# A change to a kernel

A Trainium2 kernel in raw Bass. Each change is traced through the code before it is run; then its result is given, and at the end why.

## The inputs

From the reference program:

~~~python
kernel_name = 'mk_macaron_d2_jaxref_r8_782ae7'
~~~

The reference program's inputs, by name, type and shape:

~~~text
L0_attn_hidden_states: float32 [1, 1024, 256]
L0_attn_Wq: float32 [256, 256]
L0_attn_Wk: float32 [256, 256]
L0_attn_Wv: float32 [256, 256]
L0_attn_Wo: float32 [256, 256]
L0_attn_learnable_bias: float32 [32, 128]
L0_attn_softmax_offset: float32 [32]
L0_ffn_gate_cp: float32 [2033]
L0_ffn_up_cp: float32 [2033]
L0_ffn_down_cp: float32 [2033]
L1_attn_w_q: float32 [256, 2048]
L1_attn_w_kv: float32 [256, 1024]
L1_attn_w_dense: float32 [2048, 256]
L1_ffn_w_gate_up: float32 [2048, 256]
L1_ffn_w_proj: float32 [256, 1024]
~~~

## The kernel

This version passes the check below. Parts that the changes do not touch are left out, as marked.

~~~python
from contextlib import ExitStack
import numpy as np
import concourse.bass as bass
from concourse import mybir
F32 = mybir.dt.float32
F32R = mybir.dt.float32r
BF16 = mybir.dt.bfloat16
F16 = mybir.dt.float16
U8 = mybir.dt.uint8
U32 = mybir.dt.uint32
ALU = mybir.AluOpType
ACT = mybir.ActivationFunctionType
AX_X = mybir.AxisListType.X
P = 128
S = 1024
D = 256
TB = S // P
KT = D // P
HALF = 512
INTER = 1024
MT = INTER // P
LN_EPS = 1e-5
RMS_EPS = float(np.finfo(np.float32).eps)
BIG = float(2.0 ** 100)
# ... lines 25 to 30 left out
ROWS = 96
# ... lines 32 to 38 left out
NW = INTER * D
NCHUNK = NW // P
SEG_ROWS = 32
def spline_grid():
# ... lines 43 to 46 left out
    in_next = i.reshape(NCHUNK, P) > first[:, None]
    assert (i.reshape(NCHUNK, P) - first[:, None]).max() == 1
    return first, f0, in_next
def round12(a):
    b = np.asarray(a, np.float32).view(np.uint32).astype(np.uint64)
    return ((b + 0x7FF + ((b >> 12) & 1)) & 0xFFFFF000).astype(np.uint32).view(np.float32)
def shape_constants():
# ... lines 54 to 56 left out
    g = np.zeros((2, 4, 4, NCHUNK))
# ... lines 58 to 63 left out
    gtab = np.tile(g.reshape(SEG_ROWS, NCHUNK), (3, 1)).astype(np.float32)
    u = np.arange(P) * ((NCTRL - 1.0) / (NW - 1.0))
    basis = np.zeros((2, SEG_ROWS, P), np.float32)
# ... lines 67 to 71 left out
    lo = round12(basis - hi)
    btab = np.concatenate([hi, hi, lo], axis=1).transpose(1, 0, 2).reshape(ROWS, 2 * P).copy()
    mask = in_next.T.astype(np.uint8)
    mask_in = mask.reshape(P, INTER, KT).transpose(0, 2, 1).reshape(P, NCHUNK)
    mask_dn = mask.reshape(P, D, MT).transpose(0, 2, 1).reshape(P, NCHUNK)
# ... lines 77 to 86 left out
    causal = np.where(np.arange(P)[:, None] >= np.arange(P)[None, :], 0.0, -BIG).astype(np.float32)
    mask_in, mask_dn = (np.ascontiguousarray(v).view(np.uint32) for v in (mask_in, mask_dn))
    return {"c_gtab": gtab, "c_btab": btab, "c_mask_in": mask_in, "c_mask_dn": mask_dn,
            "c_rope": rope, "c_ident": ident, "c_causal": causal}
def control_rows():
    first, _, _ = spline_grid()
    row = np.arange(SEG_ROWS)
# ... lines 94 to 97 left out
def build(nc, a):
    ctx = ExitStack()
    with ctx:
        def sem(name):
            return ctx.enter_context(nc.semaphore(name))
        class Zone:
            def __init__(self, at):
                self.at = at
            def __call__(self, name, shape, dt):
                n = 1
                for d in shape[1:]:
                    n *= d
                t = nc.alloc_sbuf_tensor_at(name, shape, dt, offset=self.at)
                self.at += -(-n * element_bytes(dt) // 32) * 32
                return t
        with ExitStack() as named:
            bank = [named.enter_context(nc.psum_tensor(f"bank{i}", [P, HALF], F32))[:, :] for i in range(8)]
        pair = [ctx.enter_context(nc.psum_tensor(f"pair{i}", [P, 2 * HALF], F32)) for i in range(2)]
        keep = Zone(16512)
        X = keep("X", [P, TB, D], F32)
        xn = keep("xn", [P, TB, D], F32)
        ln_zone = keep.at
        lnH = keep("lnH", [P, KT, S], F32R)
        lnL = keep("lnL", [P, KT, S], F32R)
# ... lines 122 to 133 left out
        zone_a = keep.at
        za = Zone(zone_a)
        W0 = za("W0", [P, 3, 2, KT * INTER], F32R)
        zone_z = za.at
        za = Zone(zone_a)
        WQ1 = za("WQ1", [P, 2, KT, H1 * DH], F32R)
        WKV1 = za("WKV1", [P, 2, KT, 2 * GR * DH], F32R)
        assert za.at <= zone_z
        z = Zone(zone_z)
        WGU1 = z("WGU1", [P, KT, 2 * INTER], F32R)
        WD1 = z("WD1", [P, MT, D], F32R)
        WO1 = z("WO1", [P, 2, H1, D], F32R)
        zone_f = z.at
        z = Zone(zone_f)
        NHR = 3
        sil = z("sil", [P, 2, HALF], F32)
        hf = z("hf", [P, 2, HALF], F32)
# ... lines 151 to 156 stand in the diff
        QN = 1024
        QC = QN // QG
        q_raw = z("q_raw", [P, 2, QN], F32)
        q_w = z("q_w", [P, 2, QN], BF16)
        q_abs = z("q_abs", [P, QN], BF16)
        q_hi = z("q_hi", [P, QN], BF16)
        q_lo = z("q_lo", [P, QN], BF16)
        q_keep = z("q_keep", [P, 6, QN], BF16)
        q_sum = z("q_sum", [P, QC], F32)
        q_s = z("q_s", [P, QC], BF16)
        q_t = z("q_t", [P, 2, QC], F32)
        assert z.at <= 229344, z.at
        z = Zone(zone_q)
        w_raw = z("w_raw", [P, 2, 2048], F32)
# ... lines 171 to 178 stand in the diff
        btabR = z("btabR", [ROWS, 2 * P], F32R)
        mask_in = z("mask_in", [P, NCHUNK // 4], U32)
# ... lines 181 to 187 stand in the diff
        V32 = z("V32", [P, 2, TB, GH, 32], F32)
        QX = z("QX", [P, TB, GH, ROWS], BF16)
        KX = z("KX", [P, TB, GH, ROWS], BF16)
        KT2 = z("KT2", [P, 2, GH, S], BF16)
        stripS = z("stripS", [P, 2, HALF], F32)
        stripT = z("stripT", [P, 2, GH, 2 * P], F32)
        M3 = z("M3", [P, TB, GH, 3], BF16)
        MT3 = z("MT3", [3 * GH, S], BF16)
        oS = z("oS", [P, S], F32)
# ... lines 197 to 202 left out
        WOA = z("WOA", [P, 2, KT, D], F32R)
        zone_pt = z.at
        PT = z("PT", [P, 2, GH, S], F32)
        assert z.at <= 229344, z.at
        z = Zone(zone_pt)
        rope = z("rope", [P, TB, 2, 2, D0], F32)
        WA = z("WA", [P, 2, KT, 3 * D], F32R)
        t1 = z("t1", [P, 2, 2, H0, D0], F32)
        t2 = z("t2", [P, 2, 2, H0, D0], F32)
        assert z.at <= 229344, z.at
        z = Zone(ln_zone)
        QT2 = z("QT2", [P, 2, GH, S], BF16)
        assert z.at <= ln_zone + 16384
        wa_raw = Zone(zone_z)("wa_raw", [P, KT, 4 * D], F32)
        z = Zone(zone_f)
        KH1 = z("KH1", [P, 2, GR, S], F16)
        VH1 = z("VH1", [P, 2, TB, GR * DH], F16)
        QH1 = z("QH1", [P, 2, 2, S], F16)
        P1 = z("P1", [P, 2, S], F32)
        PT1 = z("PT1", [P, 3, 2, S], F16)
        C1 = z("C1", [P, 2, DH], F32)
        CT1 = z("CT1", [P, 2, S], F32R)
        mx1 = z("mx1", [P, 2], F32)
        nm1 = z("nm1", [P, 2], F32)
        den1 = z("den1", [P, 2], F32)
# ... lines 228 to 238 stand in the diff
                     "w1_lo k_mm k_hi k_lo qp qp_hi qp_lo sc sc_mx sc_nm sc_exp tp tp_hi tp_lo pv1 rec_ c1 ct ct_hi ct_lo "
                     "dn dn_acc fin_tr out").split():
            s[name] = sem(name)
        w0_in = [sem(f"w0_in{i}") for i in range(3)]
        xh_in = [sem(f"xh_in{i}") for i in range(2)]
        strip_s = [sem(f"strip_s{i}") for i in range(2)]
        strip_t = [sem(f"strip_t{i}") for i in range(2)]
        quant_in = [sem(f"quant_in{i}") for i in range(2)]
        raw_in = [sem(f"raw_in{i}") for i in range(2)]
# ... lines 248 to 253 stand in the diff
            j0 = max(0, (ib + 1) * P - HALF)
            TILES1.append((ib, 0, j0, (ib + 1) * P - j0))
            for c, j in enumerate(range(0, j0, HALF)):
                TILES1.append((ib, c + 1, j, min(HALF, j0 - j)))
        N1 = len(TILES1)
        def look1_bank(i1):
            n = 5 if i1 < GH * N1 else 2
            return i1 % n, n
        def tiles2(jb):
# ... lines 263 to 272 left out
        def turn(g, slot):
            kind, d, h = TURNS.get(slot, (None, -NG, 0))
# ... lines 275 to 310 left out
        def quant_parts(t):
            n, steps = 2 * 6, 2 * MT - 1
# ... lines 313 to 325 left out
        for n in range(-1, STEPS + 1):
            if q_at(n) is not None:
# ... lines 328 to 340 left out
        block = ctx.enter_context(nc.Block())
        @block.sync
        def _(sp):
            xv = a["hidden"][0].rearrange("(t p) d -> p t d", p=P)
            sp.dma_start(ident, a["c_ident"]).then_inc(s["cst_in"], 16)
            sp.dma_start(causal[:, :], a["c_causal"]).then_inc(s["cst_in"], 16)
            for i in range(2):
                sp.dma_start(X[:, 4 * i:4 * i + 4, :], xv[:, 4 * i:4 * i + 4, :]).then_inc(xh_in[i], 16)
            sp.dma_start(btab[:, :], a["c_btab"]).then_inc(s["sp_gt"], 16)
# ... lines 350 to 363 stand in the diff
            off = a["off"]
            sp.dma_start(offb[:, :], bass.AP(off.tensor, off.offset, [[0, P], [1, H0]])).then_inc(s["off_in"], 16)
            def strip_first(v):
                if v >= 2:
                    sp.wait_ge(s["s1_max"], N1 * (v - 1))
                sp.dma_start(stripS[:, v % 2, HALF - 2 * P:HALF], a["band_rows"][v]).then_inc(strip_s[v % 2], 16)
            def strips_second(g):
                if g >= 2:
                    sp.wait_ge(s["s2_band"], NBAND * (g - 1))
                sp.dma_start(stripT[:, g % 2, :, :], a["band_cols"][GH * g:GH * (g + 1)].rearrange("h p c -> p h c")).then_inc(strip_t[g % 2], 16)
            def maxima_rows(g):
                sp.wait_ge(s["tq_ev"], count_tq(("m", g, 0)))
                if g == 0:
                    sp.wait_ge(s["pool_cst"], 11)
                if g >= 2:
                    sp.wait_ge(s["q_zero"], GH * (g - 1))
                for h in range(GH):
                    sp.dma_start(QT2[ROWS:ROWS + 3, g % 2, h, :], MT3[3 * h:3 * h + 3, :]).then_inc(s["m_in"], 16)
# ... lines 382 to 390 left out
            sp.wait_ge(s["x_new"], 2 * TB)
            for c in range(6):
                if c >= 2:
                    sp.wait_ge(s["q_round"], c - 1)
                if c < 4:
                    src = a["w_gu"][4 * P * c:4 * P * (c + 1), :].rearrange("(b p) d -> p b d", p=P)
                    sp.dma_start(q_raw[:, c % 2, :].rearrange("p (b d) -> p b d", b=4), src).then_inc(quant_in[c % 2], 16)
                else:
                    sp.dma_start(q_raw[:, c % 2, :], a["w_pj"][P * (c - 4):P * (c - 3), :]).then_inc(quant_in[c % 2], 16)
            sp.wait_ge(s["x_new"], 3 * TB)
            for c in range(5):
                if c >= 2:
                    sp.wait_ge(s["w1_lo"], c - 1)
# ... lines 404 to 410 left out
                sp.dma_start(dst, src).then_inc(raw_in[c % 2], 16)
            ov = a["out"][0].rearrange("(t p) d -> p t d", p=P)
            for tb in range(TB):
                sp.wait_ge(s["x_new"], 5 * TB + tb + 1)
                sp.dma_start(ov[:, tb, :], X[:, tb, :]).then_inc(s["out"], 16)
            sp.wait_ge(s["out"], 16 * TB)
        @block.gpsimd
        def _(pool):
            pool.memset(mhalf[:, :], -0.5).then_inc(s["pool_cst"], 1)
            pool.memset(ones[:, :], 1.0).then_inc(s["pool_cst"], 1)
            pool.wait_ge(s["pool_cst"], 2)
# ... lines 422 to 425 left out
            def squares(g):
                for t in range(2 * MT):
                    pool.wait_ge(s["sq"], 2 * MT * g + t + 1)
                    cols = sqa[:, HALF * (t // MT):HALF * (t // MT + 1)]
                    if t % MT == 0:
                        pool.tensor_scalar(cols, sq[:, t % 2, :], 1.0, 0.0, ALU.mult, ALU.add).then_inc(s["sqa"], 1)
                    else:
                        pool.wait_ge(s["sqa"], 2 * MT * g + t)
                        pool.tensor_tensor(cols, cols, sq[:, t % 2, :], ALU.add).then_inc(s["sqa"], 1)
# ... lines 435 to 440 stand in the diff
            pool.memset(MX[:, :, :, :, :], LOWEST).then_inc(s["pool_cst"], 1)
            pool.memset(stripS[:, :, 0:HALF - 2 * P], 0.0).then_inc(s["pool_cst"], 1)
            pool.memset(QX[:, :, :, :], 0.0).then_inc(s["pool_cst"], 1)
            pool.memset(KX[:, :, :, :], 0.0).then_inc(s["pool_cst"], 1)
            pool.wait_ge(s["pool_cst"], 7)
            pool.memset(KT2[ROWS:P, :, :, :], 1.0).then_inc(s["pool_cst"], 1)
            pool.wait_ge(s["v_mm"], TB)
            pool.memset(QT2[ROWS:P, :, :, :], 0.0).then_inc(s["pool_cst"], 1)
            pool.wait_ge(s["pool_cst"], 9)
            for par in range(2):
                pool.memset(V32[:, par, :, :, D0:D0 + 1], 1.0).then_inc(s["pool_cst"], 1)
            pool.wait_ge(s["v9"], TB)
            pool.wait_ge(s["pool_cst"], 11)
            for g in range(NG):
                if g >= 2:
                    pool.wait_ge(s["vst"], g)
                    for h in range(GH):
# ... lines 458 to 460 left out
                        pool.memset(QT2[ROWS:P, g % 2, h, :], 0.0).then_inc(s["q_zero"], 1)
                    pool.wait_ge(s["q_zero"], GH * (g - 1))
                    pool.wait_ge(s["pv"], TB * (g - 1))
                pool.tensor_scalar(V32[:, g % 2, :, :, 0:D0], V9[:, :, GH * g:GH * (g + 1), :], 1.0, 0.0, ALU.mult, ALU.add).then_inc(s["vst"], 1)
            norm(2)
            norm(3)
            squares(0)
            norm(4)
            norm(5)
            squares(1)
        @block.scalar
# ... lines 472 to 488 stand in the diff
                    copy(lnH[:, b % 2, HALF * (b // 2):HALF * (b // 2 + 1)], bank[b]).then_inc(s["ln_hi"], 1)
            def ffn(f, side=None):
                base, g = 2 * MT * f, f - 2
                def finish(tc):
                    act.wait_ge(s["down"], base + MT * (tc + 1))
                    for hh in range(2):
                        copy(OT[:, hh, HALF * tc:HALF * (tc + 1)], bank[2 * tc + hh]).then_inc(s["ot"], 1)
                for t in range(2 * MT + 1):
                    if t < 2 * MT:
                        act.wait_ge(s["gate"], base + t + 1)
# ... lines 499 to 504 stand in the diff
                        if base + u >= NHR:
                            act.wait_ge(s["down"], base + u - NHR + 1)
                        copy(hH[:, (base + u) % NHR, :], hf[:, u % 2, :]).then_inc(s["hhi"], 1)
                        if g >= 0:
# ... lines 509 to 514 stand in the diff
                        side(t)
                finish(1)
            def attention_weights():
                act.wait_ge(s["x_new"], TB)
                act.wait_ge(s["wa_in"], 16)
                copy(WA[:, 0, :, :], wa_raw[:, :, 0:3 * D]).then_inc(s["wa_hi"], 1)
                copy(WOA[:, 0, :, :], wa_raw[:, :, 3 * D:4 * D]).then_inc(s["wa_hi"], 1)
            def qkv():
                for tb in range(TB):
                    act.wait_ge(s["v_mm"], tb + 1)
                    copy(V9[:, tb, :, :].rearrange("p h d -> p (h d)"), bank[2 + tb % 2][:, 0:D]).then_inc(s["v9"], 1)
                    act.wait_ge(s["rt2"], tb + 1)
                    copy(QKP[:, tb, :, :, 0:D0], t1[:, tb % 2, :, :, :]).then_inc(s["p_hi"], 1)
                    act.wait_ge(s["p_r1"], tb + 1)
                    copy(QKP[:, tb, :, :, D0:2 * D0], t2[:, tb % 2, :, :, :]).then_inc(s["p_mid"], 1)
            tqb = bank[5].bitcast(BF16)
            def empty_tq(use):
                kind, g, h = use
                act.wait_ge(s["tq"], count_tq(use))
                if kind == "m":
                    if g:
                        act.wait_ge(s["m_in"], 16 * GH * g)
                    copy(MT3[:, :], tqb[0:3 * GH, :]).then_inc(s["tq_ev"], 1)
                else:
                    copy((KT2 if kind == "k" else QT2)[0:ROWS, g % 2, h, :], tqb[0:ROWS, :]).then_inc(s["tq_ev"], 1)
# ... lines 540 to 572 left out
            def outputs(g):
# ... lines 574 to 576 left out
                for b in range(2):
                    copy(oS[:, HALF * b:HALF * (b + 1)], bank[6 + b]).then_inc(s["acc_ev"], 1)
            def round_chunk(c):
# ... lines 580 to 582 left out
                copy(q_w[:, c % 2, :], q_raw[:, c % 2, :]).then_inc(s["q_round"], 1)
# ... lines 584 to 587 left out
            def quant_out(c):
                act.wait_ge(s["q_tr"], c + 1)
                src = bank[4 + c % 2].bitcast(BF16)
                if c < 4:
                    copy(WGU1[:, :, 4 * P * c:4 * P * (c + 1)], src.rearrange("p (k n) -> p k n", k=2)).then_inc(s["q_ev"], 1)
                else:
                    copy(WD1[:, :, P * (c - 4):P * (c - 3)], src.rearrange("p (k n) -> p k n", k=8)).then_inc(s["q_ev"], 1)
            def grouped():
                for t in range(16):
                    act.wait_ge(s["k_mm"], t + 1)
                    dst = KH1[:, 0, t // 2, HALF * (t % 2):HALF * (t % 2 + 1)] if t < 8 else VH1[:, 0, t - 8, :]
                    copy(dst, bank[t % 4]).then_inc(s["k_hi"], 1)
# ... lines 600 to 607 left out
                for n in range(-1, STEPS + 6):
                    if n >= 6 and (n - 6) % 4 == 3:
# ... lines 610 to 613 left out
                        copy(CT1[:, 0, HALF * (q % 2):HALF * (q % 2 + 1)], bank[7]).then_inc(s["ct_hi"], 1)
                    if 2 <= n <= STEPS + 1:
                        m = n - 2
                        for c in range(1 if block_of(m) < 4 else 2):
# ... lines 618 to 622 left out
                            copy(PT1[:, m % 3, 0, HALF * c:HALF * c + P * nb], bank[4 + at_rt[use] % 2][:, 0:P * nb]).then_inc(s["tp_hi"], 1)
# ... lines 624 to 626 left out
                    if h is not None:
                        for c in range(2):
                            act.wait_ge(s["qp"], 2 * h + c + 1)
                            copy(QH1[:, h % 2, 0, HALF * c:HALF * (c + 1)], bank[4 + at_rt[("q", h, c)] % 2]).then_inc(s["qp_hi"], 1)
            transposed(0)
            splines()
# ... lines 633 to 645 left out
            grouped()
            transposed(6)
            ffn(3)
        @block.tensor
        def _(pe):
            def products(out, lhs, rhs, passes, last_kt=KT, first=True, last=True):
                todo = [(k, l, r) for k in range(last_kt) for l, r in passes]
                for i, (k, l, r) in enumerate(todo):
                    ins = pe.matmul(out, lhs(l, k), rhs(r, k), start=first and i == 0, stop=last and i == len(todo) - 1)
# ... lines 655 to 674 stand in the diff
                    for hh in range(2):
                        for b in range(4):
                            ins = pe.transpose(bank[2 * th + hh][:, P * b:P * (b + 1)], xn[:, 4 * th + b, P * hh:P * (hh + 1)], ident)
                        ins.then_inc(s["ln_tr"], 1)
            def norm(n):
                i = TR_OF_SUB[n]
                transposed(i, s["ln_xn"], (TB * n + 4, TB * n + 8))
            def ffn(f):
                n = SUB_OF_FFN[f]
                base, g = 2 * MT * f, f - 2
# ... lines 685 to 690 stand in the diff
                        if f < 2:
                            def lhs(p, k):
                                return W0[:, m, p, INTER * k + P * mt_:INTER * k + P * (mt_ + 1)]
                        else:
                            def lhs(p, k):
                                return WGU1[:, k, INTER * m + P * mt_:INTER * m + P * (mt_ + 1)]
                        products(bank[b + t % 2], lhs, lambda p, k: ln(p, k, HALF * tc, HALF), passes).then_inc(s[name], 1)
# ... lines 698 to 703 stand in the diff
                            w = W0[:, 2, l, D * k + P * hh:D * k + P * (hh + 1)] if f < 2 else WD1[:, k, P * hh:P * (hh + 1)]
                            ins = pe.matmul(bank[2 * tc + hh], w, (hH if p == 0 else hL)[:, r, :],
                                            start=(k == 0 and i == 0), stop=(k == MT - 1 and i == len(passes) - 1))
                    ins.then_inc(s["down"], 1)
                def back(tc):
                    pe.wait_ge(s["ot"], 4 * f + 2 * tc + 2)
                    for b in range(2):
                        for q in range(2):
                            for hh in range(2):
                                tb = 2 * b + q
                                ins = pe.transpose(bank[2 * tc + b][:, D * q + P * hh:D * q + P * (hh + 1)],
# ... lines 715 to 725 stand in the diff
                        back(0)
                if g >= 0:
                    pe.wait_ge(s["sqa"], 2 * MT * (g + 1))
                    pe.wait_ge(s["silu"], base + 2 * MT)
                    for tb in range(TB):
                        ins = pe.matmul(bank[4][:, tb:tb + 1], sqa[:, P * tb:P * (tb + 1)], ones[:, 0:1], start=True, stop=True)
                    ins.then_inc(s["rs"], 1)
                back(1)
            def qkv():
# ... lines 735 to 744 left out
            def stack(use):
                kind, g, h = use
                wait_tq_bank(pe, use)
                for tb in range(TB):
                    src = {"k": KX[:, tb, h, :], "q": QX[:, tb, h, :], "m": M3[:, tb, :, :].rearrange("p h q -> p (h q)")}[kind]
                    ins = pe.transpose(tqb[0:3 * GH if kind == "m" else ROWS, P * tb:P * (tb + 1)], src, identb[:, :])
                ins.then_inc(s["tq"], 1)
            def look1(g, h, k):
                ib, _, j0, nj = TILES1[k]
                i1 = N1 * (GH * g + h) + k
                if k == 0:
                    pe.wait_ge(s["tq_ev"], count_tq(("q", g, h)))
                    if g == 0 and h == 0:
                        pe.wait_ge(s["pool_cst"], 11)
                    if g >= 2:
                        pe.wait_ge(s["q_zero"], GH * (g - 2) + h + 1)
                to, n = look1_bank(i1)
                if i1 >= n:
                    pe.wait_ge(s["s1_max"], i1 - n + 1)
                pe.matmul(bank[to][:, 0:nj], QT2[:, g % 2, h, P * ib:P * (ib + 1)], KT2[:, g % 2, h, j0:j0 + nj],
# ... lines 765 to 861 left out
            def grouped():
# ... lines 863 to 881 left out
                def scores(n):
                    h, ib = n // TB, block_of(n)
                    to = pair[n % 2]
# ... lines 885 to 888 left out
                    for c in range(1 if ib < 4 else 2):
                        nj = min(HALF, P * (ib + 1) - HALF * c)
                        out = to[:, HALF * c:HALF * c + nj]
# ... lines 892 to 894 left out
                    ins = pe.matmul(to[:, P * ib:P * (ib + 1)], identb[:, :], causalb[:, :], start=False, stop=True, skip_group_check=True)
# ... lines 896 to 903 left out
                for n in range(-1, STEPS + 6):
# ... lines 905 to 908 left out
                    if n >= 0 and q_at(n) is not None:
# ... lines 910 to 941 left out
                for b in range(4):
                    for q in range(2):
                        for hh in range(2):
                            tb = 2 * b + q
                            ins = pe.transpose(bank[b][:, D * q + P * hh:D * q + P * (hh + 1)], ACC1[:, hh, P * ORDER.index(tb):P * (ORDER.index(tb) + 1)], ident)
                    ins.then_inc(s["fin_tr"], 1)
            pe.wait_ge(s["cst_in"], 32)
            norm(0)
            splines()
# ... lines 951 to 959 left out
            pe.wait_ge(s["q_ev"], 6)
            ffn(2)
            norm(4)
            grouped()
            norm(5)
            ffn(3)
        @block.vector
        def _(dve):
            def constants():
# ... lines 969 to 1006 stand in the diff
                        dve.wait_ge(xh_in[h], 16)
                    else:
                        dve.wait_ge(s["x_new"], TB * n)
                    for tb in range(4 * h, 4 * h + 4):
                        dve.bn_stats(stats[:, tb, :], X[:, tb, :]).then_inc(s["ln_stats"], 1)
                    for tb in range(4 * h, 4 * h + 4):
                        dve.wait_ge(s["ln_stats"], TB * n + tb + 1)
                        dve.bn_aggr(mv[:, tb, :], stats[:, tb, :]).then_inc(s["ln_aggr"], 1)
                    dve.wait_ge(s["ln_aggr"], TB * n + 4 * h + 4)
                    dve.tensor_scalar(veps[:, 4 * h:4 * h + 4], mv[:, 4 * h:4 * h + 4, 1], LN_EPS, None, ALU.add).then_inc(s["ln_veps"], 1)
                for h in range(2):
# ... lines 1018 to 1023 stand in the diff
                    dve.wait_ge(s["ln_hi"], 4 * i + b + 1)
                    cols = slice(HALF * (b // 2), HALF * (b // 2 + 1))
                    dve.tensor_tensor(lnL[:, b % 2, cols], bank[b], lnH[:, b % 2, cols].bitcast(F32), ALU.subtract).then_inc(s["ln_lo"], 1)
            def ffn(f, side=None):
                n = SUB_OF_FFN[f]
                base, g = 2 * MT * f, f - 2
                def add_back(tb):
                    out = bank[tb // 2][:, D * (tb % 2):D * (tb % 2 + 1)]
                    dve.scalar_tensor_tensor(out=X[:, tb, :], in0=out, scalar=0.5 if g < 0 else rms_r[:, tb:tb + 1], in1=X[:, tb, :],
                                             op0=ALU.mult, op1=ALU.add).then_inc(s["x_new"], 1)
                for t in range(2 * MT + 1):
                    if t < 2 * MT:
                        dve.wait_ge(s["silu"], base + t + 1)
                        dve.wait_ge(s["up"], base + t + 1)
                        if base + t >= 2:
                            dve.wait_ge(s["hhi"], base + t - 1)
                            dve.wait_ge(s["hlo"], base + t - 1)
# ... lines 1041 to 1050 stand in the diff
                            add_back(tb)
                    if side:
                        side(t)
                if g >= 0:
                    dve.wait_ge(s["rs"], g + 1)
                    dve.tensor_scalar(rms_v[:, :], bank[4][:, 0:TB], 4.0 / INTER, 4.0 * RMS_EPS, ALU.mult, ALU.add).then_inc(s["rms_v"], 1)
                    dve.wait_ge(s["rms_r"], g + 1)
                for tb in range(4 if g < 0 else 0, TB):
                    dve.wait_ge(s["yt"], 4 * f + tb // 2 + 1)
                    add_back(tb)
            def attention_weights():
                for i, (dst, lo, n) in enumerate(((WA, 0, 3 * D), (WOA, 3 * D, D))):
                    dve.wait_ge(s["wa_hi"], i + 1)
                    dve.tensor_tensor(dst[:, 1, :, :], wa_raw[:, :, lo:lo + n], dst[:, 0, :, :].bitcast(F32), ALU.subtract).then_inc(s["wa_lo"], 1)
            def qkv():
                dve.wait_ge(s["off_in"], 32)
                hd = D0 // 2
                def low(tb):
                    dve.wait_ge(s["p_mid"], tb + 1)
                    dve.tensor_tensor(QKP[:, tb, :, :, 2 * D0:3 * D0], t2[:, tb % 2, :, :, :], QKP[:, tb, :, :, D0:2 * D0], ALU.subtract).then_inc(s["p_lo"], 1)
                for tb in range(TB):
# ... lines 1072 to 1079 left out
                    dve.tensor_tensor(t1[:, tb % 2, :, :, :], qk, cos, ALU.mult).then_inc(s["rt1"], 1)
                    for half in range(2):
                        to, fr = slice(hd * half, hd * (half + 1)), slice(hd * (1 - half), hd * (2 - half))
                        dve.tensor_tensor(t2[:, tb % 2, :, :, to], qk[:, :, :, fr], sin[:, :, :, to], ALU.mult).then_inc(s["rt1"], 1)
# ... lines 1084 to 1088 left out
                    dve.tensor_tensor(t2[:, tb % 2, :, :, :], t1[:, tb % 2, :, :, :], QKP[:, tb, :, :, 0:D0], ALU.subtract).then_inc(s["p_r1"], 1)
                low(TB - 1)
                dve.wait_ge(s["p_lo"], TB)
                dve.wait_ge(s["pool_cst"], 11)
            def expand(g):
                heads = slice(GH * g, GH * (g + 1))
# ... lines 1095 to 1105 left out
            def band(g, jb, h):
# ... lines 1107 to 1109 left out
                for c, (b, i0, ni) in enumerate(tiles):
                    n, at = band_of(i0, ni, jb)
                    if n > 0:
# ... lines 1113 to 1115 left out
                        dve.tensor_tensor(out, out, stripT[:, g % 2, h, at:at + n], ALU.add).then_inc(s["s2_band"], 1)
# ... lines 1117 to 1130 left out
            def maxima(g):
# ... lines 1132 to 1140 left out
                dve.tensor_scalar(mt[0][:, :, :], mt[1][:, :, :], -1.0, None, ALU.mult).then_inc(s["m_ops"], 1)
# ... lines 1142 to 1148 left out
                dve.tensor_tensor(mt[2][:, :, :], mt[0][:, :, :], M3[:, :, :, 0], ALU.subtract).then_inc(s["m_ops"], 1)
# ... lines 1150 to 1152 left out
                dve.tensor_tensor(M3[:, :, :, 2], mt[2][:, :, :], M3[:, :, :, 1], ALU.subtract).then_inc(s["m_ops"], 1)
            def outputs(g, w):
# ... lines 1155 to 1157 left out
                tok = slice(4 * w, 4 * (w + 1))
# ... lines 1159 to 1164 left out
                dve.tensor_tensor(dst, o[:, :, :, 0:D0], REC[:, tok, :].unsqueeze(3).broadcast_to([P, 4, GH, D0]), ALU.mult).then_inc(s["on"], 1)
# ... lines 1166 to 1197 left out
            def quantise(c, part):
# ... lines 1199 to 1205 left out
                def round_weights():
                    dve.wait_ge(s["q_ops"], b + 3)
                    dve.wait_ge(s["q_th2"], c + 1)
                    dve.tensor_tensor(q_hi[:, :], q_hi[:, :], q_lo[:, :], ALU.subtract).then_inc(s["q_ops"], 1)
                    dve.wait_ge(s["q_ops"], b + 4)
                    dve.tensor_tensor(hi3(q_lo), hi3(q_hi), wide(q_s[:, :]), ALU.mult).then_inc(s["q_ops"], 1)
                    dve.wait_ge(s["q_ops"], b + 5)
                    dve.tensor_tensor(q_hi[:, :], q_lo[:, :], w, ALU.subtract).then_inc(s["q_ops"], 1)
# ... lines 1214 to 1220 left out
                dve.tensor_scalar(q_s[:, :], q_sum[:, :], 1.0 / QG, QMIN, ALU.mult, ALU.max).then_inc(s["q_ops"], 1)
                dve.wait_ge(s["q_ops"], b + 2)
                for i, sg in enumerate((1.0, -1.0)):
                    dve.tensor_scalar(q_t[:, i, :], q_s[:, :], sg * 257.0 / 512.0, None, ALU.mult).then_inc(s["q_th"], 1)
# ... lines 1225 to 1227 left out
            def layer1_weights(c):
                dve.wait_ge(raw_in[c % 2], 16 * (c // 2 + 1))
                if c < 2:
                    hi, lo = (WQ1[:, p, c, :] for p in range(2))
                elif c == 2:
                    hi, lo = (WKV1[:, p, :, :].rearrange("p k n -> p (k n)") for p in range(2))
                else:
                    hi, lo = (WO1[:, p, 8 * (c - 3):8 * (c - 2), :].rearrange("p e n -> p (e n)") for p in range(2))
                dve.tensor_copy(hi, w_raw[:, c % 2, :]).then_inc(s["w1_hi"], 1)
                dve.wait_ge(s["w1_hi"], c + 1)
                dve.tensor_tensor(lo, w_raw[:, c % 2, :], hi.bitcast(F32), ALU.subtract).then_inc(s["w1_lo"], 1)
            def grouped():
                for t in range(16):
                    dve.wait_ge(s["k_hi"], t + 1)
                    hi, lo = (KH1[:, p, t // 2, HALF * (t % 2):HALF * (t % 2 + 1)] if t < 8 else VH1[:, p, t - 8, :] for p in range(2))
                    dve.tensor_tensor(lo, bank[t % 4], hi, ALU.subtract).then_inc(s["k_lo"], 1)
                def scores(n):
# ... lines 1245 to 1252 left out
                    dve.tensor_scalar(nm1[:, n % 2:n % 2 + 1], mx1[:, n % 2:n % 2 + 1], -SCALE1, None, ALU.mult).then_inc(s["sc_nm"], 1)
# ... lines 1254 to 1264 left out
                for n in range(-1, STEPS + 6):
                    if 0 <= n < STEPS:
                        scores(n)
                    if 2 <= n <= STEPS + 1:
# ... lines 1269 to 1273 left out
                        for c in range(1 if block_of(m) < 4 else 2):
# ... lines 1275 to 1277 left out
                            cols = slice(HALF * c, HALF * c + P * nb)
                            dve.tensor_tensor(PT1[:, m % 3, 1, cols], bank[4 + at_rt[use] % 2][:, 0:P * nb], PT1[:, m % 3, 0, cols], ALU.subtract).then_inc(s["tp_lo"], 1)
                    h = q_at(n)
                    if h is not None:
                        for c in range(2):
                            dve.wait_ge(s["qp_hi"], 2 * h + c + 1)
                            cols = slice(HALF * c, HALF * (c + 1))
                            dve.tensor_tensor(QH1[:, h % 2, 1, cols], bank[4 + at_rt[("q", h, c)] % 2], QH1[:, h % 2, 0, cols], ALU.subtract).then_inc(s["qp_lo"], 1)
                    if n >= 6 and (n - 6) % 4 == 3:
                        q = (n - 6) // 4
                        dve.wait_ge(s["ct_hi"], q + 1)
                        cols = slice(HALF * (q % 2), HALF * (q % 2 + 1))
                        dve.tensor_tensor(CT1[:, 1, cols], bank[7], CT1[:, 0, cols].bitcast(F32), ALU.subtract).then_inc(s["ct_lo"], 1)
                    if n >= TB and n % TB == DENSE_AT and n < STEPS:
                        accumulate(n // TB - 1)
                    if 4 <= n <= STEPS + 3:
                        m = n - 4
                        dve.wait_ge(s["rec_"], m + 1)
                        dve.wait_ge(s["pv1"], m + 1)
                        if m >= 2:
                            dve.wait_ge(s["ct"], m - 1)
                        dve.tensor_scalar(C1[:, m % 2, :], bank[6][:, 0:DH], rec1[:, m % 4:m % 4 + 1], None, ALU.mult).then_inc(s["c1"], 1)
                accumulate(H1 - 1)
                for tb in range(TB):
# ... lines 1302 to 1309 stand in the diff
            qkv()
            attention()
            attention_out()
            norm(2)
            ffn(1, side=lambda t: [quantise(*cp) for cp in quant_parts(t)])
            norm(3)
            ffn(2, side=lambda t: layer1_weights(t // 3) if t % 3 == 2 and t < 15 else None)
            norm(4)
            grouped()
            norm(5)
            ffn(3)
def kernel(**inputs):
# ... lines 1322 to 1329 left out
    arrays = {
        "hidden": x["L0_attn_hidden_states"],
        "cp": np.stack([x[f"L0_ffn_{n}_cp"][rows] for n in ("gate", "up", "down")]),
# ... lines 1333 to 1348 left out
~~~

## The check

Each version is built for the chip and then run in the instruction-level simulator with its race detector on. The run must end, and the outputs must be finite and agree with the reference within bounds. A version can fail by a data race, a semaphore race, a deadlock, NaN or inf, wrong values, a read of memory that it has not written, or a refusal by the build. The simulator fills memory that was never written with NaN and refuses most reads of bytes that still belong to an earlier tile.

## Change 1, to the kernel above

~~~diff
--- before.py
+++ after.py
@@ -151,6 +151,7 @@
         hH = z("hH", [P, NHR, HALF], F32R)
         hL = z("hL", [P, NHR, HALF], F32R)
         sq = z("sq", [P, 2, HALF], F32)
+        sqa_at = z.at
         sqa = z("sqa", [P, S], F32)
         OT = z("OT", [P, KT, S], F32)
         zone_q = z.at
@@ -171,8 +172,8 @@
         assert z.at <= 229344, z.at
         z = Zone(zone_z)
         gtab = z("gtab", [ROWS, NCHUNK], F32)
-        cprow = z("cprow", [ROWS, 2, NCHUNK], F32)
-        gcR = z("gcR", [ROWS, 2, NCHUNK], F32R)
+        cprow = z("cprow", [ROWS, 3, NCHUNK], F32)
+        gcR = z("gcR", [ROWS, 3, NCHUNK], F32R)
         assert z.at <= zone_f
         z = Zone(zone_q)
         btab = z("btab", [ROWS, 2 * P], F32)
@@ -181,7 +182,6 @@
         mask_dn = z("mask_dn", [P, NCHUNK // 4], U32)
         wf = z("wf", [P, 2, HALF], F32)
         assert z.at <= 229344
-        gc = Zone(z.at)("gc", [ROWS, NCHUNK], F32)
         z = Zone(zone_z)
         QKP = z("QKP", [P, TB, 2, H0, 24], BF16)
         V9 = z("V9", [P, TB, H0, D0], F32)
@@ -228,11 +228,9 @@
         rec1 = z("rec1", [P, 4], F32)
         assert z.at <= 229344, z.at
         ACC1 = xn[:, :, :].rearrange("p t d -> p (t d)").rearrange("p (k s) -> p k s", k=KT)
-        z = Zone(zone_z + 48 * 1024)
-        causal = z("causal", [P, P], F32)
-        assert z.at <= zone_f
+        causal = Zone(sqa_at)("causal", [P, P], F32)
         s = {}
-        for name in ("cst_in cst pool_cst off_in sp_gc sp_gt sp_mask sp_a sp_b sp_wf sp_pred sp_hi sp_lo ln_stats ln_aggr "
+        for name in ("cst_in cst pool_cst off_in sp_gc sp_gp sp_gh sp_gl sp_gt sp_mask sp_a sp_b sp_wf sp_pred sp_hi sp_lo ln_stats ln_aggr "
                      "ln_veps ln_rstd ln_xn ln_tr ln_hi ln_lo x_new gate up silu h hhi hlo down ot yt sq sqa rs rms_v "
                      "rms_r wa_in wa_hi wa_lo qk_mm v_mm rt1 rt2 p_hi p_r1 p_mid p_lo v9 qx vst tq tq_ev s1 s1_max m_ops "
                      "eo s2 s2_band m_in q_zero s2_exp pv acc_ev otr on wo_mm den q_th q_th2 q_round q_abs_ q_ops q_tr q_ev w1_hi "
@@ -248,6 +246,21 @@
         TR_OF_SUB = [0, 1, 3, 4, 5, 6]
         SUB_OF_FFN = [0, 2, 3, 5]
         PASSES3 = ((0, 0), (0, 1), (1, 0))
+        CHUNKS = [(0, 0), (0, 2), (1, 0), (1, 2), (0, 1), (0, 3), (1, 1), (2, 0), (1, 3), (2, 1), (2, 2), (2, 3)]
+        PIECES = [(0, slice(0, NCHUNK // 2)), (1, slice(0, NCHUNK // 2)), (0, slice(NCHUNK // 2, NCHUNK)), (1, slice(NCHUNK // 2, NCHUNK)),
+                  (2, slice(0, NCHUNK))]
+        AHEAD = 4
+        CHUNKS_AT = {0: [4, 5], 1: [6, 7], 2: [8], 3: [9], 4: [10], 5: [11]}
+        def chunks_in(f, t):
+            return CHUNKS_AT.get(t, []) if f == 0 else []
+        def chunk_banks(j):
+            if j < AHEAD:
+                return 4 + j % 2, 6 + j % 2
+            return (0, 1) if j in (5, 7) else (2, 3)
+        def chunk_before(j):
+            return {4: None, 5: None, 6: 4, 7: 5, 8: 6, 9: 8, 10: 9, 11: 10}[j] if j >= AHEAD else (j - 2 if j >= 2 else None)
+        def count_chunks(pieces):
+            return max(CHUNKS.index(p) for p in pieces) + 1
         PASSES2 = ((0, 0), (0, 1))
         TILES1 = []
         for ib in range(TB):
@@ -350,14 +363,12 @@
             for r in range(3):
                 sp.dma_start(gtab[SEG_ROWS * r:SEG_ROWS * (r + 1), :], a["c_gtab"][SEG_ROWS * r:SEG_ROWS * (r + 1), :]).then_inc(s["sp_gt"], 16)
             for m in range(3):
-                if m == 2:
-                    sp.wait_ge(s["sp_gc"], 3)
                 for r in range(3):
-                    sp.dma_start(cprow[SEG_ROWS * r:SEG_ROWS * (r + 1), m % 2, :], a["cp"][m]).then_inc(w0_in[m], 16)
-                if m == 0:
+                    sp.dma_start(cprow[SEG_ROWS * r:SEG_ROWS * (r + 1), m, :], a["cp"][m]).then_inc(w0_in[m], 16)
+                if m == 1:
                     sp.dma_start(mask_in[:, :], a["c_mask_in"]).then_inc(s["sp_mask"], 16)
-                    sp.dma_start(mask_dn[:, :], a["c_mask_dn"]).then_inc(s["sp_mask"], 16)
-            sp.wait_ge(s["sp_gc"], 9)
+            sp.dma_start(mask_dn[:, :], a["c_mask_dn"]).then_inc(s["sp_mask"], 16)
+            sp.wait_ge(s["sp_lo"], 12)
             sp.dma_start(wa_raw[:, :, :], a["wqkvo"].rearrange("(k p) n -> p k n", p=P)).then_inc(s["wa_in"], 16)
             sp.wait_ge(s["x_new"], TB)
             sp.dma_start(rope[:, :, :, :, :].rearrange("p t w q d -> p (t w q d)"), a["c_rope"]).then_inc(s["off_in"], 16)
@@ -435,6 +446,11 @@
                 pool.wait_ge(s["rms_v"], g + 1)
                 pool.tensor_tensor(rms_r[:, :], rms_v[:, :], mhalf[:, :], ALU.pow).then_inc(s["rms_r"], 1)
             norm(0)
+            pool.wait_ge(s["sp_gt"], 64)
+            for i in range(2, 5):
+                m, cols = PIECES[i]
+                pool.wait_ge(w0_in[m], 48)
+                pool.tensor_tensor(cprow[:, m, cols], gtab[:, cols], cprow[:, m, cols], ALU.mult).then_inc(s["sp_gp"], 1)
             norm(1)
             pool.wait_ge(s["x_new"], TB)
             pool.memset(V32[:, :, :, :, :], 0.0).then_inc(s["pool_cst"], 1)
@@ -472,17 +488,25 @@
         def _(act):
             def copy(out, in_):
                 return act.activation(out, in_, ACT.Copy)
+            def chunk_first(j):
+                act.wait_ge(s["sp_a"], j + 1)
+                if j >= 2:
+                    act.wait_ge(s["sp_lo"], j - 1)
+                copy(wf[:, j % 2, :], bank[chunk_banks(j)[0]]).then_inc(s["sp_wf"], 1)
+            def chunk_high(j):
+                m, c = CHUNKS[j]
+                act.wait_ge(s["sp_pred"], j + 1)
+                copy(W0[:, m, 0, HALF * c:HALF * (c + 1)], wf[:, j % 2, :]).then_inc(s["sp_hi"], 1)
             def splines():
-                for j in range(13):
-                    if j < 12:
-                        act.wait_ge(s["sp_a"], j + 1)
-                        if j >= 2:
-                            act.wait_ge(s["sp_lo"], j - 1)
-                        copy(wf[:, j % 2, :], bank[4 + j % 2]).then_inc(s["sp_wf"], 1)
+                for j in range(AHEAD + 1):
+                    if j < AHEAD:
+                        chunk_first(j)
                     if j >= 1:
-                        m, c = (j - 1) // 4, (j - 1) % 4
-                        act.wait_ge(s["sp_pred"], j)
-                        copy(W0[:, m, 0, HALF * c:HALF * (c + 1)], wf[:, (j - 1) % 2, :]).then_inc(s["sp_hi"], 1)
+                        chunk_high(j - 1)
+                for i in range(2, 5):
+                    m, cols = PIECES[i]
+                    act.wait_ge(s["sp_gp"], i - 1)
+                    copy(gcR[:, m, cols], cprow[:, m, cols]).then_inc(s["sp_gh"], 1)
             def transposed(i):
                 for b in range(4):
                     act.wait_ge(s["ln_tr"], 4 * i + b + 1)
@@ -499,6 +523,8 @@
                         if base + t >= 2:
                             act.wait_ge(s["h"], base + t - 1)
                         act.activation(sil[:, t % 2, :], bank[4 + t % 2], ACT.Silu).then_inc(s["silu"], 1)
+                    for j in chunks_in(f, t):
+                        chunk_first(j)
                     if t >= 1:
                         u = t - 1
                         act.wait_ge(s["h"], base + u + 1)
@@ -509,6 +535,8 @@
                             if 2 * MT * g + u >= 2:
                                 act.wait_ge(s["sqa"], 2 * MT * g + u - 1)
                             act.activation(sq[:, u % 2, :], hf[:, u % 2, :], ACT.Square).then_inc(s["sq"], 1)
+                    for j in chunks_in(f, t):
+                        chunk_high(j)
                     if t == MT + 2:
                         finish(0)
                     if side:
@@ -655,20 +683,22 @@
                 return ins
             def ln(part, k, lo, n):
                 return (lnH if part == 0 else lnL)[:, k, lo:lo + n]
+            def chunk(j):
+                m, c = CHUNKS[j]
+                pe.wait_ge(s["sp_gl"], 5 if m == 2 else m + 1 if j < AHEAD else m + 3)
+                view = gcR[:, m, :].rearrange("p (i k) -> p k i", k=KT if m < 2 else MT)
+                rhs = view[:, c // 2, HALF * (c % 2):HALF * (c % 2 + 1)] if m < 2 else view[:, 2 * c:2 * c + 2, :]
+                to, last = chunk_banks(j), chunk_before(j)
+                if last is not None:
+                    pe.wait_ge(s["sp_wf"], last + 1)
+                pe.matmul(bank[to[0]], btabR[:, 0:P], rhs, start=True, stop=True).then_inc(s["sp_a"], 1)
+                if last is not None:
+                    pe.wait_ge(s["sp_pred"], last + 1)
+                pe.matmul(bank[to[1]], btabR[:, P:2 * P], rhs, start=True, stop=True).then_inc(s["sp_b"], 1)
             def splines():
-                pe.wait_ge(s["cst"], 3)
-                for j in range(12):
-                    m, c = j // 4, j % 4
-                    if c == 0:
-                        pe.wait_ge(s["sp_gc"], 3 * (m + 1))
-                    view = gcR[:, m % 2, :].rearrange("p (i k) -> p k i", k=KT if m < 2 else MT)
-                    rhs = view[:, c // 2, HALF * (c % 2):HALF * (c % 2 + 1)] if m < 2 else view[:, 2 * c:2 * c + 2, :]
-                    if j >= 2:
-                        pe.wait_ge(s["sp_wf"], j - 1)
-                    pe.matmul(bank[4 + j % 2], btabR[:, 0:P], rhs, start=True, stop=True).then_inc(s["sp_a"], 1)
-                    if j >= 2:
-                        pe.wait_ge(s["sp_pred"], j - 1)
-                    pe.matmul(bank[6 + j % 2], btabR[:, P:2 * P], rhs, start=True, stop=True).then_inc(s["sp_b"], 1)
+                pe.wait_ge(s["cst"], 1)
+                for j in range(AHEAD):
+                    chunk(j)
             def transposed(i, ready, per_half):
                 for th in range(2):
                     pe.wait_ge(ready, per_half[th])
@@ -685,6 +715,8 @@
                 passes = PASSES3 if f < 2 else PASSES2
                 def gate_up(t):
                     tc, mt_ = t // MT, t % MT
+                    if f == 0 and t in (0, 4):
+                        pe.wait_ge(s["sp_lo"], count_chunks([(0, t // 4), (0, t // 4 + 2), (1, t // 4), (1, t // 4 + 2)]))
                     for m, (b, name, freed) in enumerate(((4, "gate", "silu"), (6, "up", "h"))):
                         if base + t >= 2:
                             pe.wait_ge(s[freed], base + t - 1)
@@ -698,6 +730,8 @@
                 def down(t):
                     tc, k = t // MT, t % MT
                     pe.wait_ge(s["hlo"], base + t + 1)
+                    if f == 0 and t < MT and t % 2 == 0:
+                        pe.wait_ge(s["sp_lo"], count_chunks([(2, t // 2)]))
                     r = (base + t) % NHR
                     for hh in range(2):
                         for i, (l, p) in enumerate(passes):
@@ -715,11 +749,11 @@
                                                    OT[:, hh, HALF * tc + P * tb:HALF * tc + P * (tb + 1)], ident)
                         ins.then_inc(s["yt"], 1)
                 pe.wait_ge(s["ln_lo"], 4 * TR_OF_SUB[n] + 4)
-                if f == 0:
-                    pe.wait_ge(s["sp_lo"], 12)
                 for t in range(2 * MT + 2):
                     if t < 2 * MT:
                         gate_up(t)
+                    for j in chunks_in(f, t):
+                        chunk(j)
                     if t >= 2:
                         down(t - 2)
                     if t == MT + 4:
@@ -969,38 +1003,42 @@
                 dve.wait_ge(s["cst_in"], 32)
                 dve.tensor_copy(identb[:, :], ident).then_inc(s["cst"], 1)
                 dve.tensor_copy(causalb[:, :], causal[:, :]).then_inc(s["cst"], 1)
-            def splines():
+            def spline_tables():
                 dve.wait_ge(s["sp_gt"], 64)
                 dve.tensor_copy(btabR[:, :], btab[:, :]).then_inc(s["cst"], 1)
-                def coefficients(m):
+                for i in range(2):
+                    coefficients(i)
+            def splines():
+                for j in range(AHEAD + 1):
+                    if j < AHEAD:
+                        chunk_select(j)
+                    if j >= 1:
+                        chunk_low(j - 1)
+            def coefficients(i):
+                m, cols = PIECES[i]
+                if i < 2:
                     dve.wait_ge(w0_in[m], 48)
-                    if m:
-                        dve.wait_ge(s["sp_gc"], 3 * m)
-                    dve.tensor_tensor(gc[:, :], gtab[:, :], cprow[:, m % 2, :], ALU.mult).then_inc(s["sp_gc"], 1)
-                    dve.wait_ge(s["sp_gc"], 3 * m + 1)
-                    if m == 2:
-                        dve.wait_ge(s["sp_b"], 4)
-                    dve.tensor_copy(gcR[:, m % 2, :], gc[:, :]).then_inc(s["sp_gc"], 1)
-                    dve.wait_ge(s["sp_gc"], 3 * m + 2)
-                    lo = gcR[SEG_ROWS:2 * SEG_ROWS, m % 2, :]
-                    dve.tensor_tensor(lo, gc[SEG_ROWS:2 * SEG_ROWS, :], lo.bitcast(F32), ALU.subtract).then_inc(s["sp_gc"], 1)
-                coefficients(0)
-                coefficients(1)
-                dve.wait_ge(s["sp_mask"], 32)
-                for j in range(13):
-                    if j == 5:
-                        coefficients(2)
-                    if j < 12:
-                        m, c = j // 4, j % 4
-                        dve.wait_ge(s["sp_wf"], j + 1)
-                        dve.wait_ge(s["sp_b"], j + 1)
-                        mask = (mask_in if m < 2 else mask_dn)[:, :].bitcast(U8)[:, HALF * c:HALF * (c + 1)]
-                        dve.copy_predicated(wf[:, j % 2, :], mask, bank[6 + j % 2]).then_inc(s["sp_pred"], 1)
-                    if j >= 1:
-                        m, c = (j - 1) // 4, (j - 1) % 4
-                        dve.wait_ge(s["sp_hi"], j)
-                        cols = slice(HALF * c, HALF * (c + 1))
-                        dve.tensor_tensor(W0[:, m, 1, cols], wf[:, (j - 1) % 2, :], W0[:, m, 0, cols].bitcast(F32), ALU.subtract).then_inc(s["sp_lo"], 1)
+                    dve.tensor_tensor(cprow[:, m, cols], gtab[:, cols], cprow[:, m, cols], ALU.mult).then_inc(s["sp_gc"], 1)
+                    dve.wait_ge(s["sp_gc"], 2 * i + 1)
+                    dve.tensor_copy(gcR[:, m, cols], cprow[:, m, cols]).then_inc(s["sp_gc"], 1)
+                    dve.wait_ge(s["sp_gc"], 2 * i + 2)
+                else:
+                    dve.wait_ge(s["sp_gh"], i - 1)
+                lo = gcR[SEG_ROWS:2 * SEG_ROWS, m, cols]
+                dve.tensor_tensor(lo, cprow[SEG_ROWS:2 * SEG_ROWS, m, cols], lo.bitcast(F32), ALU.subtract).then_inc(s["sp_gl"], 1)
+            def chunk_select(j):
+                m, c = CHUNKS[j]
+                if j in (0, CHUNKS.index((2, 0))):
+                    dve.wait_ge(s["sp_mask"], 16 if j == 0 else 32)
+                dve.wait_ge(s["sp_wf"], j + 1)
+                dve.wait_ge(s["sp_b"], j + 1)
+                mask = (mask_in if m < 2 else mask_dn)[:, :].bitcast(U8)[:, HALF * c:HALF * (c + 1)]
+                dve.copy_predicated(wf[:, j % 2, :], mask, bank[chunk_banks(j)[1]]).then_inc(s["sp_pred"], 1)
+            def chunk_low(j):
+                m, c = CHUNKS[j]
+                dve.wait_ge(s["sp_hi"], j + 1)
+                cols = slice(HALF * c, HALF * (c + 1))
+                dve.tensor_tensor(W0[:, m, 1, cols], wf[:, j % 2, :], W0[:, m, 0, cols].bitcast(F32), ALU.subtract).then_inc(s["sp_lo"], 1)
             def norm(n):
                 for h in range(2):
                     if n == 0:
@@ -1018,6 +1056,8 @@
                     dve.wait_ge(s["ln_rstd"], 2 * n + h + 1)
                     for tb in range(4 * h, 4 * h + 4):
                         dve.tensor_scalar(xn[:, tb, :], X[:, tb, :], mv[:, tb, 0:1], rstd[:, tb:tb + 1], ALU.subtract, ALU.mult).then_inc(s["ln_xn"], 1)
+                if n == 0:
+                    spline_tables()
                 transposed(TR_OF_SUB[n])
             def transposed(i):
                 for b in range(4):
@@ -1041,10 +1081,14 @@
                         if g >= 0 and 2 * MT * g + t >= 2:
                             dve.wait_ge(s["sq"], 2 * MT * g + t - 1)
                         dve.tensor_tensor(hf[:, t % 2, :], sil[:, t % 2, :], bank[6 + t % 2], ALU.mult).then_inc(s["h"], 1)
+                    for j in chunks_in(f, t):
+                        chunk_select(j)
                     if t >= 1:
                         u = base + t - 1
                         dve.wait_ge(s["hhi"], u + 1)
                         dve.tensor_tensor(hL[:, u % NHR, :], hf[:, u % 2, :], hH[:, u % NHR, :].bitcast(F32), ALU.subtract).then_inc(s["hlo"], 1)
+                    for j in chunks_in(f, t):
+                        chunk_low(j)
                     if t == MT + 5 and g < 0:
                         for tb in range(4):
                             dve.wait_ge(s["yt"], 4 * f + tb // 2 + 1)
@@ -1302,8 +1346,10 @@
                     dve.wait_ge(s["fin_tr"], tb // 2 + 1)
                     dve.tensor_tensor(X[:, tb, :], bank[tb // 2][:, D * (tb % 2):D * (tb % 2 + 1)], X[:, tb, :], ALU.add).then_inc(s["x_new"], 1)
             norm(0)
+            splines()
+            for i in range(2, 5):
+                coefficients(i)
             constants()
-            splines()
             ffn(0)
             norm(1)
             attention_weights()
~~~

### Trace

1. The hunks, in order.
 - `sqa_at` is recorded; `causal` moves there from `zone_z + 48 * 1024`.
 - `cprow` and `gcR` grow from 2 to 3 slots; `gc` goes.
 - Semaphores `sp_gp`, `sp_gh` and `sp_gl` are new.
 - `CHUNKS`, `PIECES`, `CHUNKS_AT`, `chunk_banks` and `chunk_before` are new: 4 chunks ahead on banks 4-7, 8 chunks inside `ffn(0)` on banks 0-3.
 - SP: no `sp_gc` waits; `mask_in` is issued after `m == 1`, `mask_dn` after the loop, both on `sp_mask`; `wa_raw` waits for `sp_lo` 12.
 - Pool: three products in place in `cprow`, on `sp_gp`.
 - ACT: `chunk_first`/`chunk_high`, and copies to `gcR` on `sp_gh`.
 - PE: `chunk(j)`; `cst` wait 3 becomes 1; `sp_lo` waits move into `gate_up` and `down`.
 - DVE: `spline_tables` inside `norm(0)`; `coefficients(2..4)` and `constants()` after `splines()`; the `sp_mask` wait splits into 16 and 32.

2. Space in `zone_z`. `NCHUNK` = 1024*256/128 = 2048, so `gtab` is 8192 B, and `cprow` and `gcR` are 24576 B each: 57344. `zone_f - zone_z` is `WGU1` 16384 + `WD1` 8192 + `WO1` 2*16*256*4 = 32768 (16 heads by the slices `8 * (c - 3):8 * (c - 2)`, c = 3, 4), also 57344. `assert z.at <= zone_f` holds with equality.

3. `causal` at `sqa_at`: is it overwritten before `constants()` reads it? It lies 4096+4096+6144+6144+4096 = 24576 B above `zone_f` and takes 512 B. `gcR` ends at `zone_f`; `btab`, masks and `wf` start at `zone_q`, above `sqa` and `OT`. `ffn(0)` writes neither `sq` nor `sqa` (`g` = -2). The attention overlays printed, `wa_raw` at `zone_z` apart, are written after `x_new` reaches `TB`. `constants()` waits for `cst_in` 32 and precedes `ffn(0)` on DVE. No overlap.

4. The `cst` wait of 1: could another increment meet it? DVE runs `norm(0)`, hence `spline_tables`, before `constants()`; the first increment is the `btabR` copy. PE's printed use of `identb` is in attention and beyond, after DVE results produced after `constants()`; ScalarE and VectorE queues are strict FIFO as the Trainium skill's PSUM page states. Closed as far as printed.

5. Coefficients. `sp_gc` rises to 4: piece 0 waits for 1 and 2, piece 1 for 3 and 4. Pool's pieces 2-4 wait for `sp_gt` 64 (btab plus three `gtab` parts) and `w0_in[m]` 48 (three parts). ACT waits for `sp_gp` 1, 2, 3, DVE for `sp_gh` 1, 2, 3, and `sp_gl` reaches 5. Halves 0..1023 and 1024..2047 are disjoint between DVE and Pool. The lo subtraction has both inputs at partition 32, one quadrant.

6. PE's reads of `gcR`. For m < 2 the column is 2*i+k; even c takes i in 0..511, columns below 1024. The four ahead chunks have c = 0 or 2 and wait for `sp_gl` 1 or 2. Later ones have odd c and wait for m+3 = 3 or 4. m = 2 reads all columns and waits for 5. Each matches its piece.

7. `W0` readers. `gate_up(0)` needs c = 0, 2 of m = 0, 1: highest index 3, so `sp_lo` 4. `gate_up(4)` needs c = 1, 3: indices 4, 5, 6, 8, so 9. `down` at t = 0, 2, 4, 6 needs indices 7, 9, 10, 11, so 8, 10, 11, 12. Chunk 8 is issued at trip 2, before `gate_up(4)`; chunk 7 at trip 1, before `down(0)` at trip 2. `down(6)` at trip 8 follows trip 5's chunk 11. Counts agree.

8. Banks. Chunks 4, 6, 8, 9, 10, 11 use banks 2 and 3, and `chunk_before` gives 4, 6, 8, 9, 10 for the later ones. Chunks 5 and 7 use banks 0 and 1, and 7 follows 5. The first pair follows the transposes, released by PE's `ln_lo` wait. `down(0)` reuses banks 0, 1 after `sp_lo` 8, which implies `sp_pred` 8 and `sp_wf` 8. Banks 2, 3 take `down(8)` at trip 10, after `sp_lo` 12. No PSUM overlap.

9. A deadlock in trips 0, 1, 4? Trip 0: PE issues `gate_up(0)`, chunks 4 and 5 without waits; ACT's `chunk_first(5)` needs `sp_lo` 4, already there; DVE selects 4, 5, ACT highs follow, DVE lows follow. Trip 1: chunk 6 waits for `sp_wf` 5 and `sp_pred` 5, both from trip 0; `chunk_first(7)` needs `sp_lo` 6, trip 0. Trip 4: PE's chunk 10 waits for chunk 9 of trip 3; ACT's hH(3) waits for `down` 1, issued at trip 2. At trip 5 chunk 11 waits for 10. No cycle. The SP wait for `sp_lo` 12 blocks only `wa_raw` and later DMAs, none feeding `ffn(0)`. `wa_raw` covers 8192 B, exactly `gtab`, whose Pool reads reach `sp_lo` 12 through `sp_gp`, `sp_gh` and `sp_gl`.

10. The masks. SP issues `sp.dma_start(mask_in[:, :], a["c_mask_in"]).then_inc(s["sp_mask"], 16)` after `cprow` slot 1, then three `cprow` DMAs for m = 2, then `sp.dma_start(mask_dn[:, :], a["c_mask_dn"]).then_inc(s["sp_mask"], 16)`. No SP wait lies between them, so both can be in flight. DVE's `chunk_select(0)` has `dve.wait_ge(s["sp_mask"], 16 if j == 0 else 32)`. Does 16 prove that `mask_in` landed?

11. The Trainium skill's DMA page says up to 16 engines finish independently and that, with two DMAs in flight on one semaphore, a wait for the first multiple can be met partly by the second DMA's increments; completion is not FIFO per issuing engine. Thus eight increments from `mask_in` and eight from `mask_dn` can make 16 with part of `mask_in` unwritten. Before the change the wait was for 32, the full sum. Do DVE's other waits order it? `w0_in[0]` and `w0_in[1]` at 48 cover only `cprow`; nothing orders `mask_dn` after `mask_in` or after DVE's wait. Nothing closes it. The next wait, 32 at chunk 7, is complete.

12. Other shared counts: `xh_in`, `w0_in`, `quant_in`, `raw_in` are split per transfer or slot; `cst_in` and `sp_gt` are awaited in full. Only the 16 on `sp_mask` is partial with a second DMA open.

13. Weighing: layout, banks, counts and progress hold. The single fault is the partial `sp_mask` wait, present in program structure on every schedule, since no edge separates the two increments. The same gap lets `copy_predicated` read `mask_in` early, but the ambiguous wait is met first. The forecast is a semaphore race at `chunk_select(0)`.

Verdict before the run: it fails with a semaphore race (chance of passing: 10 in 100).

### Result

The version failed with a semaphore race.

~~~text
SemaphoreRace: DVE (I-13067) waits for semaphore $109 sp_mask >= 16, which can be met by SP (I-152) (incremented it to 16) and also by SP (I-156) (incremented it to 32): on hardware the wait may pass after either.
~~~

## Trying a fix

Steps 10 and 11 found it: DVE's wait for `sp_mask` >= 16 (I-13067) can be met by SP's I-152 or I-156, the `mask_in` and `mask_dn` transfers. Each transfer needs its own count; a second semaphore for `mask_dn` supplies it without an SP stall.

~~~diff
--- before.py
+++ after.py
@@ -231,5 +231,5 @@
         causal = Zone(sqa_at)("causal", [P, P], F32)
         s = {}
-        for name in ("cst_in cst pool_cst off_in sp_gc sp_gp sp_gh sp_gl sp_gt sp_mask sp_a sp_b sp_wf sp_pred sp_hi sp_lo ln_stats ln_aggr "
+        for name in ("cst_in cst pool_cst off_in sp_gc sp_gp sp_gh sp_gl sp_gt sp_mask sp_mask_dn sp_a sp_b sp_wf sp_pred sp_hi sp_lo ln_stats ln_aggr "
                      "ln_veps ln_rstd ln_xn ln_tr ln_hi ln_lo x_new gate up silu h hhi hlo down ot yt sq sqa rs rms_v "
                      "rms_r wa_in wa_hi wa_lo qk_mm v_mm rt1 rt2 p_hi p_r1 p_mid p_lo v9 qx vst tq tq_ev s1 s1_max m_ops "
@@ -368,5 +368,5 @@
                 if m == 1:
                     sp.dma_start(mask_in[:, :], a["c_mask_in"]).then_inc(s["sp_mask"], 16)
-            sp.dma_start(mask_dn[:, :], a["c_mask_dn"]).then_inc(s["sp_mask"], 16)
+            sp.dma_start(mask_dn[:, :], a["c_mask_dn"]).then_inc(s["sp_mask_dn"], 16)
             sp.wait_ge(s["sp_lo"], 12)
             sp.dma_start(wa_raw[:, :, :], a["wqkvo"].rearrange("(k p) n -> p k n", p=P)).then_inc(s["wa_in"], 16)
@@ -1030,5 +1030,5 @@
                 m, c = CHUNKS[j]
                 if j in (0, CHUNKS.index((2, 0))):
-                    dve.wait_ge(s["sp_mask"], 16 if j == 0 else 32)
+                    dve.wait_ge(s["sp_mask" if j == 0 else "sp_mask_dn"], 16)
                 dve.wait_ge(s["sp_wf"], j + 1)
                 dve.wait_ge(s["sp_b"], j + 1)
~~~

Each mask semaphore now has a single 16-count increment, so 16 proves that its transfer landed. Chunk 0 waits for `mask_in`, and chunk 7, the first with m = 2, waits for `mask_dn`. One more semaphore is taken, and the message's $109 suggests room. No space or order changes. The remaining risk is a fault hidden behind this one; the printed banks, counts and reads of `W0` appear sound, so a pass is likely. Chance of passing: 88 in 100.

The patched version passed the check.

The pass confirms the diagnosis, and the patch cures the fault. Each mask load has its own semaphore, so both may still be in flight together, and it gives up only one more semaphore. The three hunks belong together and were tested as one. The pass bears on the simulator alone, as the patched version was not run on a chip. No other printed place needs the same mending.

## Why change 1 failed

The deciding rule is in the Trainium skill's page on DMA: a wait proves that the loads it counts have landed only if no load outside that count can supply part of it. Before the change, DVE waited for 32, the full sum, ahead of any select, which protected both masks.

A chip would be exposed too: `copy_predicated` could read `mask_in` bytes not yet landed and select wrong spline values (not run).

The trace in hindsight. The forecast of a semaphore race at `chunk_select(0)` was right, and step 11 decided it. One detail of step 9 is false: PE does not issue chunks 4 and 5 without waits, since `chunk(j)` waits there for `sp_gl` 3 (and `gate_up(0)` before it for `sp_lo` 4). DVE raises both counts before its `ffn(0)`, so the step's finding of no cycle stands. The patched version keeps the new layout, banks, chunk counts and issue order, and its pass settles for the simulator the doubts closed in steps 2 to 9. Step 4 rested partly on left-out lines, as it says for `identb`; step 2 inferred 16 heads from the `WO1` slices, because the line that sets `H1` is left out.

To carry over. When a change splits a wait for the sum of several DMAs into earlier partial waits, check that no DMA which a partial wait does not count can add to the semaphore before that wait is met. An increment ordered after the wait, or after the increments that the wait counts, is safe. If neither order holds, keep the wait for the full sum, add such an order, or give each load its own semaphore.
